# A change to a kernel

A Trainium2 kernel in raw Bass. Each change is traced through the code before it is run; then its result is given, and at the end why.

## The inputs

From the reference program:

~~~python
kernel_name = 'mk_gnn_preln_d1_gnn_r8_57709c'
_drawn_inputs = setup_inputs
def setup_inputs(seed: int=0):
    np.random.seed(seed)
    _w = jnp.asarray
    def _rec_inputs():
        import jax
        import jax.numpy as jnp
        _gk = jax.random.key(seed)
        x = -0.0003713 + 1 * jax.random.normal(jax.random.fold_in(_gk, 1), (12500, 128), jnp.float32)
        src = jax.random.randint(jax.random.fold_in(_gk, 2), (200000,), 0, 12500, jnp.int32)
        dst = jax.random.randint(jax.random.fold_in(_gk, 3), (200000,), 0, 12500, jnp.int32)
        _o = jnp.argsort(dst, stable=True)
        src = src[_o]
        dst = dst[_o]
        return (x, src, dst)
    x, src, dst = _rec_inputs()
    def _L0_gnn_setup():
        import jax, jax.numpy as jnp
        import numpy as np
        N, E, D, H = (12500, 75000, 128, 512)
        key = jax.random.key(seed)
        ks = jax.random.split(key, 9)
        s = 0.05
        return {'z': jax.random.normal(ks[0], (N, D), dtype=jnp.float32), 'edge_index': jax.random.randint(ks[1], (2, E), 0, N, dtype=jnp.int64), 'Wg': jax.random.normal(ks[2], (D, D), dtype=jnp.float32) * s, 'Ws': jax.random.normal(ks[3], (D, D), dtype=jnp.float32) * s, 'bg': jnp.zeros((D,), dtype=jnp.float32), 'W1': jax.random.normal(ks[4], (D, H), dtype=jnp.float32) * s, 'b1': jnp.zeros((H,), dtype=jnp.float32), 'W2': jax.random.normal(ks[5], (H, H), dtype=jnp.float32) * s, 'b2': jnp.zeros((H,), dtype=jnp.float32), 'W3': jax.random.normal(ks[6], (H, D), dtype=jnp.float32) * s, 'b3': jnp.zeros((D,), dtype=jnp.float32)}
    _L0_gnn_all = _L0_gnn_setup()
    _L0_gnn_in = {k: v for k, v in _L0_gnn_all.items() if k in ('Wg', 'Ws', 'bg', 'W1', 'b1', 'W2', 'b2', 'W3', 'b3')}
    del _L0_gnn_all
    return {'x': x, 'src': src, 'dst': dst, 'L0_gnn_Wg': _L0_gnn_in['Wg'], 'L0_gnn_Ws': _L0_gnn_in['Ws'], 'L0_gnn_bg': _L0_gnn_in['bg'], 'L0_gnn_W1': _L0_gnn_in['W1'], 'L0_gnn_b1': _L0_gnn_in['b1'], 'L0_gnn_W2': _L0_gnn_in['W2'], 'L0_gnn_b2': _L0_gnn_in['b2'], 'L0_gnn_W3': _L0_gnn_in['W3'], 'L0_gnn_b3': _L0_gnn_in['b3']}
def setup_inputs(seed=0):
    import zlib
    import numpy as np
    out = dict(_drawn_inputs(seed))
    spreads = {'L0_gnn_bg': (0.0, 0.1),
     'L0_gnn_b1': (0.0, 0.1),
     'L0_gnn_b2': (0.0, 0.1),
     'L0_gnn_b3': (0.0, 0.1)}
    factors = {}
    for name, (base, spread) in spreads.items():
        noise = np.random.default_rng([zlib.crc32(name.encode()), seed]).standard_normal(out[name].shape)
        drawn = base * np.exp(spread * noise) if base else spread * noise
        out[name] = jnp.asarray(drawn.astype(out[name].dtype))
    for name, factor in factors.items():
        out[name] = (out[name] * factor).astype(out[name].dtype)
    return out
~~~

## The kernel

This version passes the check below. Parts that the changes do not touch are left out, as marked.

~~~python
from contextlib import ExitStack
import numpy as np
import concourse.bass as bass
from concourse import mybir
ALU = mybir.AluOpType
ACT = mybir.ActivationFunctionType
AX = mybir.AxisListType
F32 = mybir.dt.float32
F16 = mybir.dt.float16
I32 = mybir.dt.int32
P = 128
ROWS = 16
DVE_ROWS = 2
GT = 8
RG = 8
RING = RG * GT
RW = 258
EARLY_STEPS = 2
BLK = 256
SUB = 128
W = 19
REACH = 21
PB = 31
PERIOD_STEPS = (4, 2, 4) * 6
UT = 36
UCH = 4
CT = UT // UCH
PIECE = 6
WIDEST = 7
WSLOTS = 4
PAIRS_BETWEEN = (1, 1, 2, 1, 1, 2, 1, 2, 1, 1, 2, 1, 1, 2, 1, 2)
ARENA = 29638
SCALE = 1024.0
FAR = 32.0
EPS = 1e-5
def at(eng, sem, value):
    if not isinstance(value, int) or value > 0:
        eng.wait_ge(sem, value)
def wait_alone(eng, sem, value, passed):
    eng.wait_ge(sem, value)
    eng.sem_inc(passed)
def gnn_program(nc, x, src, dst, Wg, Ws, bg, W1, b1, W2, b2, W3, b3, out):
    N, D = x.shape
    E = src.shape[0]
    H = W1.shape[1]
    HC = H // P
    NT = BLK // P
    TILES = -(-E // P)
    BLOCKS = -(-N // BLK)
    SUBS = BLOCKS * NT
    UNITS = BLOCKS - PB
    STEPS = PB * NT
    GROUPS = 2 * STEPS + 1
    CHUNK = P * ROWS
    CHUNKS = N // CHUNK
    REST = N - CHUNKS * CHUNK
    RP, RR = REST // 2, 2
    TC = CHUNKS + 1
    IC = -(-TILES // P)
    STRIP = IC * P
    FULLQ = E // STRIP
    ODD = E % STRIP
    TB = -(-IC // 4)
    PAD_FROM = FULLQ // 32 * 32
    OFF = 2 * N
    MEAN_BUFS = 4
    HI = 8 * CHUNKS + 1
    HG = HI + HI % 2
    PAIRS = -(-HI // 2)
    PIECES = [(a, a + PIECE if a + WIDEST < HI else HI) for a in range(0, HI - 1, PIECE)]
    NP = len(PIECES)
    UT0 = PB * BLK * E // (N * P) - 20
    UC = IC * P - UT0
    assert D == P and ROWS == 2 * GT and UNITS == len(PERIOD_STEPS) and STEPS == EARLY_STEPS + sum(PERIOD_STEPS) and REST <= 2 * P
    assert REST and REST % 2 == 0 and ODD and CHUNKS >= 3 and HI <= P and NP == 2 * WSLOTS and PIECE % 2 == 0
    assert max(hi - lo for lo, hi in PIECES) == WIDEST and PAIRS == 3 + sum(PAIRS_BETWEEN) and len(PAIRS_BETWEEN) == HC * HC
    assert RG == 8 and TILES > 3 * 512 and TILES - 512 * 3 <= 512
    assert 8 * GROUPS - W == 16 * (STEPS - 1) - 16 + REACH
    def window_first(s):
        return 16 * s - 16
    def is_unit(m):
        return m >= PB
    PERIODS, ORDER = [], []
    for n, count in enumerate(PERIOD_STEPS):
        s0 = PERIODS[-1][0][-1] + 1 if PERIODS else EARLY_STEPS
        blocks = [s0 // 2 - 1] + [PB + n - 1] * (n > 0) + [s0 // 2] * (count == 4)
        PERIODS.append((range(s0, s0 + count), blocks))
        ORDER += blocks
    LAST_UNIT, LAST_POOL = len(ORDER), len(ORDER) + 1
    ORDER += [BLOCKS - 1, PB - 1]
    PLACE = {m: k for k, m in enumerate(ORDER)}
    assert sorted(ORDER) == list(range(BLOCKS))
    with ExitStack() as ctx:
        def sb(name, shape, dt):
            return ctx.enter_context(nc.sbuf_tensor(name, shape, dt))
        def sem(name):
            return ctx.enter_context(nc.semaphore(name))
        table = nc.dram_tensor("h_table", (N, 2 * D), F16, kind="Internal").ap()
        codes_dram = nc.dram_tensor("unit_codes", (HI, P), F16, kind="Internal").ap()
        wg = sb("wg", [P, D], F32)
        ws = sb("ws", [P, D], F32)
        w1 = sb("w1", [P, H], F32)
        w2 = sb("w2", [P, HC, H], F32)
        w3 = sb("w3", [P, HC, D], F32)
        bgc = sb("bgc", [P, 1], F32)
        b1c = sb("b1c", [P, HC], F32)
        b2c = sb("b2c", [P, HC], F32)
        b3c = sb("b3c", [P, 1], F32)
        outT = sb("outT", [P, BLK], F32)
        ident = sb("ident", [P, P], F32)
        ident16 = sb("ident16", [P, P], F16)
        iota = sb("iota", [P, BLK], F32)
        ones32 = sb("ones32", [1, P], F32)
        ones16 = sb("ones16", [P, P], F16)
        ones_col = sb("ones_col", [P, 1], F32)
        threshold = sb("threshold", [P, 1], F32)
        base_tab = sb("base_tab", [P, SUBS], F32)
        first_row = sb("first_row", [1, SUBS], F32)
        iota16 = sb("iota16", [P, P], F16)
        node16 = sb("node16", [P, BLK], F16)
        code_ptr = sb("code_ptr", [P, 2], F32)
        before16 = sb("before16", [P, P], F16)
        eps = sb("eps", [P, 1], F32)
        primed = sb("primed", [P, 1], F32)
        dense = sb("dense", [P, (2 * HC + 3) * BLK + NT * D], F32)
        ring = sb("ring", [P, RING * RW], F16)
        ring_tiles = ring[:].rearrange("p (t w) -> p t w", w=RW)
        STAGED = 2 * IC * P
        stage = ring[:, 0:2 * STAGED].bitcast(I32).rearrange("p (k c e) -> p k c e", k=2, c=IC)
        stage_rows = ring[:, 0:2 * STAGED].bitcast(I32).rearrange("p (k e) -> p k e", k=2)
        stagef = ring[:, RING * RW - 2 * STAGED:].bitcast(F32).rearrange("p (k c e) -> p k c e", k=2, c=IC)
        idx_all = sb("idx_all", [P, IC * P], I32)
        dst_all = sb("dst_all", [P, IC * P], F32)
        idx_by_chunk = idx_all[:].rearrange("p (q c) -> p c q", c=IC)
        dst_by_chunk = dst_all[:].rearrange("p (q c) -> p c q", c=IC)
        begun = sb("begun", [P, 1], F32)
        reach_row = dense[0:1, 2 * GT * P:2 * GT * P + SUBS]
        lead_row = sb("lead_row", [1, SUBS], I32)
        unit_reach = sb("unit_reach", [1, UNITS], F32)
        unit_row = sb("unit_row", [1, UNITS], I32)
        general_idx = sb("general_idx", [P, 1], I32)
        counts = sb("counts", [P, SUBS], F32)
        total = sb("total", [P, 1], F32)
        weight = sb("weight", [P, 2], F32)
        sub_share = sb("sub_share", [P, 2], F32)
        high_part = sb("high_part", [P, 2, D], F32)
        unit_weight = sb("unit_weight", [P, NT], F32)
        unit_share = sb("unit_share", [P, NT], F32)
        unit_high = high_part
        mean_rows = sb("mean_rows", [P, MEAN_BUFS + NT, D], F32)
        group_all = sb("group_all", [P, UC], F16)
        code_all = sb("code_all", [P, UC], F16)
        inside = sb("inside", [P, UT], F32)
        outside = sb("outside", [P, UT], F32)
        earlier_sum = outside
        group16 = sb("group16", [P, 2 * UT], F16)
        carry16 = sb("carry16", [P, HG], F16)
        q_sb = sb("q_sb", [P, P], F32)
        qd = sb("qd", [P, HI], F32)
        qlT = sb("qlT", [P, P], F16)
        general = sb("general", [1, 1], I32)
        xin = sb("xin", [P, CHUNKS * ROWS + RR, D], F32)
        tab = xin[:].bitcast(F16)
        arena = sb("arena", [P, ARENA], F16)
        A_LB = HI * RW
        A_COUNT = A_LB + UT * HG
        A_EARLIER = A_COUNT + UT // 2 * HG
        A_PAY = A_EARLIER + UT * UT
        A_OHR = A_PAY + 2 * UT * HI
        A_W = A_OHR + 2 * CT * P
        unit_msgs = arena[:, 0:A_LB].rearrange("p (g w) -> p g w", w=RW)
        codes = arena[:, A_LB:A_LB + HI * P]
        hits = arena[:, A_LB:A_COUNT].rearrange("p (t g) -> p t g", g=HG)
        group_count = arena[:, A_COUNT:A_EARLIER].rearrange("p (t g) -> p t g", g=HG)
        earlier = arena[:, A_EARLIER:A_PAY].rearrange("p (d t) -> p d t", t=UT)
        oh_pay = arena[:, A_PAY:A_OHR].rearrange("p (t k g) -> p t k g", k=2, g=HI)
        group_of = group16[:, UT:2 * UT]
        group_before = bass.AP(tensor=group_of.tensor, offset=0, ap=[group_of.ap[0], [1, UT], [1, UT]])
        oh_rank = arena[:, A_OHR:A_W].rearrange("p (b t w) -> p b t w", b=2, t=CT)
        wide = arena[:, A_W:A_W + WSLOTS * WIDEST * BLK].rearrange("p (s g d) -> p s g d", s=WSLOTS, d=BLK)
        wide_l = arena[:, A_W:A_W + WSLOTS * WIDEST * BLK].rearrange("p (s g j w) -> p s g j w", s=WSLOTS, g=WIDEST, j=2)
        assert HI * P <= A_OHR - A_LB and A_EARLIER - A_LB <= 4 * PIECE * P and A_PAY - A_LB <= 6 * PIECE * P
        assert HG % 2 == 0 and UT % 4 == 0 and HI <= HG
        hval = arena[:, A_OHR:A_OHR + 4 * ROWS * (D + 2)].bitcast(F32).rearrange("p (s r d) -> p s r d", s=2, r=ROWS)
        SPLIT = 2 * UC
        split = [arena[:, k * SPLIT:(k + 1) * SPLIT].bitcast(I32) for k in range(8)]
        norm = arena[:, 0:4 * ROWS * 13].bitcast(F32)
        stats = norm[:, 0:12 * ROWS].rearrange("p (s r k) -> p s r k", s=2, k=6)
        pair_sums = norm[:, 12 * ROWS:16 * ROWS].rearrange("p (s r k) -> p s r k", s=2, k=2)
        apart, variance = (norm[:, k * ROWS:(k + 2) * ROWS].rearrange("p (s r) -> p s r", s=2) for k in (16, 18))
        sdev, scale, shift = (norm[:, k * ROWS:(k + 2) * ROWS].rearrange("p (s r) -> p s r", s=2) for k in (20, 22, 24))
        onehot = sb("onehot", [P, 2, W, P], F16)
        mask = onehot[:].rearrange("p b j w -> p (b j w)")[:, 0:TILES]
        tblk = sb("tblk", [P, 3, NT, 2 * D], F16)
        xblk = sb("xblk", [P, 3, NT, D], F32)
        SLOTS = 3
        h2T = dense[:, 0:HC * BLK].rearrange("p (c n) -> p c n", c=HC)
        h3T = dense[:, HC * BLK:2 * HC * BLK].rearrange("p (c n) -> p c n", c=HC)
        hownT, meanT, h1T = (dense[:, (2 * HC + k) * BLK:(2 * HC + k + 1) * BLK] for k in range(3))
        preT = dense[:, 2 * HC * BLK:(2 * HC + 2) * BLK]
        count = arena[:, 0:2 * BLK].bitcast(F32)
        share = arena[:, 2 * BLK:4 * BLK].bitcast(F32)
        oblk = dense[:, (2 * HC + 3) * BLK:].rearrange("p (t d) -> p t d", t=NT)
        banks = ctx.enter_context(nc.psum_tensor("banks", [P, 8, 512], F32))
        flat_ps = banks[:].rearrange("p b c -> p (b c)")
        seg_ps = [banks[:, b, :] for b in range(2)]
        main_ps = seg_ps[0]
        own_ps = banks[:, 3, 0:BLK]
        mean_ps = banks[:, 3, BLK:2 * BLK]
        pre_ps = banks[:, 3, :]
        out_ps = banks[:, 2, 0:BLK].rearrange("p (t d) -> p t d", t=NT)
        l1_ps = banks[:, 3, 0:BLK]
        l2_ps = [banks[:, 4 + c // 2, (c % 2) * BLK:(c % 2 + 1) * BLK] for c in range(HC)]
        outT_ps = banks[:, 4, 0:BLK]
        l3_ps = [banks[:, 4 + c % 2, (c // 2) * BLK:(c // 2 + 1) * BLK] for c in range(HC)]
        unit_ps = [banks[:, 6 + b, :] for b in range(2)]
        place_ps = banks[:, 1, 0:3 * UT].rearrange("p (k t) -> p k t", k=3)
        rank_ps = banks[:, 1, 3 * UT:4 * UT]
        iota_ps = banks[:, 1, 6 * UT + 2 * W:6 * UT + 2 * W + HG]
        rel_ps = banks[:, 1, 6 * UT:6 * UT + 2 * W].rearrange("p (b j) -> p b j", b=2)
        carry_ps = banks[:, 2, 512 - HI:512]
        q_ps = banks[:, 7, 0:2 * HI]
        qT_ps = banks[:, 7, P:2 * P]
        turn_ps = [banks[:, b, :] for b in (4, 5, 6, 7, 0, 1, 2, 3)]
        first_ps = flat_ps[:, 2 * 512:2 * 512 + TILES]
        begun_ps = banks[0:1, 6, 0:P]
        verdict_ps = banks[0:1, 7, 0:1]
        gen_sum_ps = banks[:, 0, 0:BLK]
# ... lines 229 to 331 left out
        def ring_column(slot):
            if isinstance(slot, int):
                return ring[:, slot * RW:slot * RW + 2 * D + 1]
            return ring[:, bass.ds(slot * RW, 2 * D + 1)]
        def window_slot(q, lead, j):
            if q == 0:
                return j
            first = window_first(q) % RING + j
            if first + REACH < RING:
                return lead + first
            if first >= RING:
                return lead + (first - RING)
            return (lead + first) & (RING - 1)
        def chunk_rows(c):
            if c < CHUNKS:
                return P, ROWS, xin[:, c * ROWS:(c + 1) * ROWS]
            return RP, RR, xin[:, CHUNKS * ROWS:CHUNKS * ROWS + RR]
        def dve_rows(c):
            return max(1, DVE_ROWS * chunk_rows(c)[1] // ROWS)
        def table_whole(eng):
            for s in range(2):
                eng.wait_ge(table_in[s], 16 * ((TC + 1 - s) // 2))
        def over_blocks(eng, step):
            step(0, 0)
            with eng.Fori(1, BLOCKS - 1) as m:
                step(m, m)
            step(BLOCKS - 1, BLOCKS - 1)
        def again_over_blocks(eng, step):
            with eng.Fori(0, BLOCKS - 1) as m:
                step(m, m + BLOCKS)
            step(BLOCKS - 1, 2 * BLOCKS - 1)
        def over_all_tiles(eng, m, step):
            step(0, m * TILES + 1)
            with eng.Fori(1, TILES - 1) as t:
                step(t, m * TILES + t + 1)
            step(TILES - 1, (m + 1) * TILES)
        def is_general(eng):
            eng.wait_ge(general_ready, 1)
            return eng.value_load(general[0:1, 0:1], min_val=0, max_val=1) > 0
        def block_rows(m):
            if isinstance(m, int) and m == BLOCKS - 1:
                left = N - m * BLK
                return [(t, min(P, left - t * P)) for t in range(NT) if left > t * P]
            return None
        def width(m):
            return N - m * BLK if isinstance(m, int) and m == BLOCKS - 1 else BLK
        def slot_use(k):
            return k % SLOTS, k // SLOTS + 1
        def mean_of(m):
            if is_unit(m):
                return unit_mean_done, NT * (m - PB + 1), MEAN_BUFS
            return mean_done, NT * (m + 1), m % 2 * NT
        block = ctx.enter_context(nc.Block())
        @block.sync
        def _(sp):
# ... lines 387 to 393 left out
                            (b1c[:], b1.rearrange("(c p) -> p c", p=P)),
                            (b2c[:], b2.rearrange("(c p) -> p c", p=P)),
                            (b3c[:], b3.rearrange("(p o) -> p o", o=1))):
                sp.dma_start(to, frm, allow_slow_non_contiguous=frm is not W1).then_inc(weights_in, 16)
            for c in range(TC):
                p, rows, _held = chunk_rows(c)
                sp.wait_ge(pair_ready, c + 1)
                sp.dma_start(t_chunk[c] if c < CHUNKS else t_rest, tab[0:p, c * ROWS:c * ROWS + rows]
                             ).then_inc(table_in[c % 2], 16)
            def parts_of(m):
                parts = block_rows(m) or [(0, BLK)]
                return [(t, n, 16 * NT // len(parts)) for t, n in parts]
            def rows(dram, m, t, n):
                if n == BLK:
                    return dram[bass.ds(m * BLK, BLK), :].rearrange("(t p) d -> p t d", t=NT)
                return dram[m * BLK + t * P:m * BLK + t * P + n, :]
            def held(buf, t, n):
                return buf if n == BLK else buf[0:n, t]
            def load_table(m, slot, tsem):
                for t, n, inc in parts_of(m):
                    sp.dma_start(held(tblk[:, slot], t, n), rows(table, m, t, n)).then_inc(tsem, inc)
            def load_x(m, slot, xsem):
                for t, n, inc in parts_of(m):
                    sp.dma_start(held(xblk[:, slot], t, n), rows(x, m, t, n)).then_inc(xsem, inc)
            def store_block(m, k):
                sp.wait_ge(oblk_ready, k + 1)
                for t, n, inc in parts_of(m):
                    sp.dma_start(rows(out, m, t, n), held(oblk, t, n)).then_inc(out_in, inc)
            def load_first(m, slot):
                load_table(m, slot, tblk_in[slot])
                load_x(m, slot, xblk_in[slot])
            def store_and_load(m, k, slot, following):
                if following is not None:
                    sp.wait_ge(pre_turned, k + 1)
                    load_table(following, slot, tblk_in[slot])
                store_block(m, k)
                if following is not None:
                    load_x(following, slot, xblk_in[slot])
            def spread_codes(n):
                sp.wait_ge(qlT_ready, n + 1)
                sp.dma_start(codes_dram, qlT[0:HI]).then_inc(codes_out, 16)
                sp.wait_ge(codes_out, 16 * (n + 1))
                sp.dma_start(codes, codes_dram.rearrange("(o g) w -> o (g w)", o=1).partition_broadcast(P)
                             ).then_inc(codes_in, 16)
            def again(m, k):
                sp.wait_ge(oblk_ready, k)
                load_table(m, 0, gen_tblk_in)
                load_x(m, 0, gen_xblk_in)
                store_block(m, k)
            table_whole(sp)
            def finish_block(k):
                slot, _use = slot_use(k)
                store_and_load(ORDER[k], k, slot, ORDER[k + SLOTS] if k + SLOTS < BLOCKS else None)
            for k in range(SLOTS):
                load_first(ORDER[k], k)
            spread_codes(0)
            for n, (_steps, blocks) in enumerate(PERIODS):
                for m in blocks[:-1]:
                    finish_block(PLACE[m])
                if n < UNITS - 1:
                    spread_codes(n + 1)
                finish_block(PLACE[blocks[-1]])
            finish_block(LAST_UNIT)
            finish_block(LAST_POOL)
            repeat = is_general(sp)
            sp.wait_ge(out_in, 16 * NT * BLOCKS)
            with sp.If(repeat):
                again_over_blocks(sp, again)
                sp.wait_ge(out_in, 2 * 16 * NT * BLOCKS)
        @block.gpsimd
        def _(pool):
            nc.gpsimd.memset(ident[:], 0.0).then_inc(ident_zero, 1)
            pool.wait_ge(ident_zero, 1)
            nc.gpsimd.affine_select(out=ident[:], in_=ident[:], compare_op=ALU.not_equal, fill=1.0, base=0,
                                    pattern=[[-1, P]], channel_multiplier=1).then_inc(ident_ready, 1)
            nc.gpsimd.iota(iota[:], pattern=[[1, BLK]], base=0, channel_multiplier=0,
                           allow_small_or_imprecise_dtypes=True).then_inc(iota_ready, 1)
            pool.wait_ge(ident_ready, 1)
            nc.gpsimd.tensor_copy(ident16[:], ident[:]).then_inc(ident_ready, 1)
            nc.gpsimd.iota(threshold[:], pattern=[[0, 1]], base=0, channel_multiplier=SUB,
                           allow_small_or_imprecise_dtypes=True).then_inc(iota_ready, 1)
            nc.gpsimd.iota(base_tab[:, 0:STEPS], pattern=[[SUB, STEPS]], base=0, channel_multiplier=0,
                           allow_small_or_imprecise_dtypes=True).then_inc(iota_ready, 1)
            nc.gpsimd.iota(base_tab[:, STEPS:SUBS], pattern=[[SUB, SUBS - STEPS]], base=STEPS * SUB - 1, channel_multiplier=0,
                           allow_small_or_imprecise_dtypes=True).then_inc(iota_ready, 1)
            nc.gpsimd.iota(first_row[:], pattern=[[16, SUBS]], base=-15, channel_multiplier=0,
                           allow_small_or_imprecise_dtypes=True).then_inc(iota_ready, 1)
            table_whole(pool)
            pool.wait_ge(turned, 2 * TB)
            pool.wait_ge(idx_turned, TB)
            def gather_group(g):
                for j in range(GT):
                    nc.gpsimd.indirect_dma_start(
                        out=ring_tiles[:, g % RG * GT + j, 0:2 * D], out_offset=None, in_=table,
                        in_offset=bass.IndirectOffsetOnAxis(ap=idx_all[:, g * GT + j:g * GT + j + 1], axis=0),
                    ).then_inc(gathered[g % RG], 16)
            for pair in range(GROUPS // 2):
                if pair >= RG // 2:
                    wait_alone(pool, seg_done, pair - 2, issuing)
                gather_group(2 * pair)
                gather_group(2 * pair + 1)
            wait_alone(pool, seg_done, GROUPS // 2 - 2, issuing)
            gather_group(GROUPS - 1)
            with pool.If(is_general(pool)):
                def gather_tile(t, n):
                    wait_alone(pool, gen_idx_ready, n, issuing)
                    nc.gpsimd.indirect_dma_start(
                        out=ring_tiles[:, 0, 0:2 * D], out_offset=None, in_=table,
                        in_offset=bass.IndirectOffsetOnAxis(ap=general_idx[:, 0:1], axis=0),
                    ).then_inc(gen_gathered, 16)
                with pool.Fori(0, BLOCKS) as m:
                    pool.sem_inc(gen_counting)
                    over_all_tiles(pool, m, gather_tile)
                    wait_alone(pool, gen_seg, (m + 1) * TILES, issuing)
                    pool.inc_swdge_sem([gen_gathered], [16 * TILES], mode="sub")
        @block.tensor
        def _(pe):
            pe.wait_ge(ident_ready, 1)
            for b in range(2 * TB):
                k, c0 = b // TB, b % TB * 4
                pe.wait_ge(stage_cast, k + 1)
                for c in range(c0, min(c0 + 4, IC)):
                    mm = nc.tensor.transpose(turn_ps[b][:, (c - c0) * P:(c - c0 + 1) * P],
                                             stagef[:, k, c, :], ident[:])
                mm.then_inc(turned, 1)
            pe.wait_ge(idx_turned, TB)
            pe.wait_ge(dst_turned, TB)
            pe.wait_ge(consts_ready, 1)
            for c0 in range(0, TILES, 512):
                n = min(512, TILES - c0)
                mm = nc.tensor.matmul(first_ps[:, c0:c0 + n], ones32[:], dst_all[0:1, c0:c0 + n], start=True, stop=True)
            mm.then_inc(first_spread, 1)
            pe.wait_ge(begun_ready, 1)
            nc.tensor.matmul(begun_ps, begun[:], ident[:], start=True, stop=True).then_inc(begun_turned, 1)
            def begin_sums(s):
                at(pe, mean_done, s)
                for g in range(2 * s + 1 if s else 0, 2 * s + 3):
                    pe.wait_ge(gathered[g % RG], 16 * GT * (g // RG + 1))
                pe.wait_ge(onehot_ready, s + 1)
                if s == 0:
                    return None
                return pe.value_load(lead_row[0:1, s:s + 1], min_val=0, max_val=REACH)
            def sum_tiles(s, lead, tiles):
                for j in tiles:
                    mm = nc.tensor.matmul(main_ps[:, 0:2 * D + 1], onehot[:, s % 2, j, :],
                                          ring_column(window_slot(s, lead, j)), start=(j == 0), stop=(j == W - 1))
                    if j == W - 1:
                        mm.then_inc(seg_done, 1)
            def segment(s):
                sum_tiles(s, begin_sums(s), range(W))
            def some(total, of, part):
                return range(total * part // of, total * (part + 1) // of)
            def turn_own(slot):
                for t in range(NT):
                    for half in range(2):
                        mm = nc.tensor.matmul(own_ps[:, t * P:(t + 1) * P], tblk[:, slot, t, half * D:(half + 1) * D],
                                              ident16[:], start=(half == 0), stop=(half == 1))
                return mm
            def turn_rows(k, slot, use, means, mean_count, buf):
                at(pe, pre_ready, k)
                pe.wait_ge(tblk_in[slot], 16 * NT * use)
                turn_own(slot)
                pe.wait_ge(means, mean_count)
                for t in range(NT):
                    mm = nc.tensor.transpose(mean_ps[:, t * P:(t + 1) * P], mean_rows[:, buf + t, :], ident[:])
                mm.then_inc(pre_turned, 1)
            def turn(k):
                slot, use = slot_use(k)
                turn_rows(k, slot, use, *mean_of(ORDER[k]))
            def carry_groups(n):
                pe.wait_ge(group_count_ready, n + 1)
                at(pe, oblk_ready, PLACE[PERIODS[n - 1][1][0]] if n else 0)
                for t in range(UT // 4):
                    mm = nc.tensor.matmul(carry_ps, before16[:], group_count[:, t, 0:HI], start=(t == 0), stop=(t == UT // 4 - 1))
                mm.then_inc(carry_done, 1)
# ... lines 569 to 577 left out
            def turn_codes(n):
                pe.wait_ge(q_ready, n + 1)
                nc.tensor.transpose(qT_ps, q_sb[:], ident[:]).then_inc(qT_done, 1)
# ... lines 581 to 613 left out
            def layer1(m, k, again=False):
                w = width(m)
                pe.wait_ge(pre_ready, k + 1)
                nc.tensor.matmul(l1_ps[:, 0:w], ws[:], hownT[:, 0:w], start=True, stop=False)
                if again:
                    pe.wait_ge(gen_mean_ready, k - BLOCKS + 1)
                nc.tensor.matmul(l1_ps[:, 0:w], wg[:], meanT[:, 0:w], start=False, stop=True).then_inc(l1_done, 1)
# ... lines 621 to 655 left out
            def turn_out(k, carried=0):
                pe.wait_ge(outT_ready, k + 1)
                at(pe, oblk_ready, k)
                at(pe, carry_taken, carried)
                for t in range(NT):
                    mm = nc.tensor.transpose(out_ps[:, t], outT[:, t * P:(t + 1) * P], ident[:])
                mm.then_inc(l4_done, 1)
# ... lines 663 to 685 left out
            def first_layers(m, k):
                layer1(m, k)
                layer2(m, k)
            def last_layers(m, k):
                layer3(m, k)
                layer4(k)
            def layers_and_segment(k, following, step, carried=0):
                lead = begin_sums(step)
                layer4(k, lambda q: sum_tiles(step, lead, [q]))
                sum_tiles(step, lead, range(HC, 12))
                turn_out(k, carried)
                layer2(following, k + 1, lambda c: sum_tiles(step, lead, range(12 + 2 * c, min(14 + 2 * c, W))))
# ... lines 698 to 706 left out
                def beside_first(slot):
                    sum_tiles(steps[0], lead, range(min(2 * slot, W), min(2 * slot + 2, W)))
                    if slot == 9 and not last:
                        carry_groups(n + 1)
                    if slot == HC * HC - 1 and n:
                        turn(k + 1)
                    pr = 3 + sum(PAIRS_BETWEEN[:slot])
                    gather_pairs(n, range(pr, pr + PAIRS_BETWEEN[slot]))
# ... lines 715 to 745 left out
                    def beside_third(slot):
                        nonlocal lead
                        if slot == 3:
                            lead = begin_sums(steps[3])
                        if slot >= 4:
                            sum_tiles(steps[3], lead, some(W, 12, slot - 4))
# ... lines 752 to 754 left out
                    def beside_short(slot):
                        if slot == 9:
                            place_chunk(n + 1, 0)
                            place_chunk(n + 1, 1)
# ... lines 759 to 786 left out
            turn(LAST_POOL)
            layer1(PB - 1, LAST_POOL)
            pe.wait_ge(total_ready, 1)
            nc.tensor.matmul(verdict_ps, total[:], ones_col[:], start=True, stop=True).then_inc(verdict_turned, 1)
            layer2(PB - 1, LAST_POOL)
            last_layers(PB - 1, LAST_POOL)
            turn_out(LAST_POOL)
            with pe.If(is_general(pe)):
# ... lines 795 to 800 left out
        def _(act):
# ... lines 802 to 806 left out
            def norm_sdev(c):
                s = c % 2
                p, rows, _held = chunk_rows(c)
                act.wait_ge(moments_done, c + 1)
                nc.scalar.activation(sdev[0:p, s, 0:rows], variance[0:p, s, 0:rows], ACT.Sqrt,
                                     bias=eps[0:p, 0:1], scale=1 / (D * SCALE ** 2)).then_inc(sdev_ready, 1)
# ... lines 813 to 826 left out
            def cast_stage():
                for k, s in enumerate((src_in, dst_in)):
                    act.wait_ge(s, 32)
                    nc.scalar.copy(stagef[:, k], stage[:, k]).then_inc(stage_cast, 1)
            def take_dst():
                for q in range(TB):
                    n = min(4, IC - 4 * q)
                    act.wait_ge(turned, TB + q + 1)
                    nc.scalar.copy(dst_by_chunk[:, 4 * q:4 * q + n],
                                   turn_ps[TB + q][:, 0:n * P].rearrange("p (c q) -> p c q", c=n)).then_inc(dst_turned, 1)
                act.wait_ge(dst_turned, TB)
# ... lines 838 to 851 left out
            def take_rows(k):
                act.wait_ge(pre_turned, k + 1)
                nc.scalar.mul(preT, pre_ps, 1 / SCALE).then_inc(pre_ready, 1)
            def take_own(k):
                act.wait_ge(pre_turned, k + 1)
                nc.scalar.mul(hownT, own_ps, 1 / SCALE).then_inc(pre_ready, 1)
            def after_layer1(m, k):
                w = width(m)
                act.wait_ge(l1_done, k + 1)
                nc.scalar.activation(h1T[:, 0:w], l1_ps[:, 0:w], ACT.Relu, bias=bgc[:, 0:1]).then_inc(h1_ready, 1)
            def after_layer2(m, k):
                w = width(m)
                for c in range(HC):
                    if c % 2 == 0:
                        act.wait_ge(l2_done, HC // 2 * k + c // 2 + 1)
                    nc.scalar.activation(h2T[:, c, 0:w], l2_ps[c][:, 0:w], ACT.Tanh, bias=b1c[:, c:c + 1]
                                         ).then_inc(h2_ready, 1)
            def after_layer3(m, k, cs=range(HC)):
                w = width(m)
                for c in cs:
                    act.wait_ge(l3_done, HC * k + c + 1)
                    nc.scalar.activation(h3T[:, c, 0:w], l3_ps[c][:, 0:w], ACT.Tanh, bias=b2c[:, c:c + 1]
                                         ).then_inc(h3_ready, 1)
            def take_out(k):
                act.wait_ge(outT_done, k + 1)
                at(act, l4_done, k)
                nc.scalar.activation(outT[:], outT_ps, ACT.Identity, bias=b3c[:, 0:1]).then_inc(outT_ready, 1)
            def first_layers(m, k):
                take_rows(k)
                after_layer1(m, k)
                after_layer2(m, k)
# ... lines 883 to 891 left out
            def take_carry(n):
                act.wait_ge(carry_done, n + 1)
                at(act, picked_ready, 2 * n)
                nc.scalar.copy(carry16[:, 0:HI], carry_ps).then_inc(carry_taken, 1)
            def take_q(n):
                act.wait_ge(q_done, UCH * (n + 1))
                at(act, qd_held, n)
                nc.scalar.copy(q_sb[:, 0:2 * HI], q_ps).then_inc(q_ready, 1)
            def take_codes(n):
                act.wait_ge(qT_done, n + 1)
                at(act, codes_out, 16 * n)
                nc.scalar.copy(qlT[:], qT_ps).then_inc(qlT_ready, 1)
# ... lines 904 to 956 left out
            take_out(LAST_UNIT)
            first_layers(PB - 1, LAST_POOL)
            after_layer3(PB - 1, LAST_POOL)
            take_out(LAST_POOL)
            def again(m, k):
                take_own(k)
                after_layer1(m, k)
                after_layer2(m, k)
                after_layer3(m, k)
                take_out(k)
            with act.If(is_general(act)):
                again_over_blocks(act, again)
        @block.vector
        def _(dve):
            nc.vector.memset(stage_rows[PAD_FROM:P, 0], 0).then_inc(stage_padded, 1)
            nc.vector.memset(stage_rows[PAD_FROM:P, 1], OFF).then_inc(stage_padded, 1)
            nc.vector.memset(eps[:], EPS / SCALE ** 2)
            nc.vector.memset(ones32[:], 1.0)
            nc.vector.memset(ones_col[:], 1.0)
            nc.vector.memset(q_sb[:], 0.0)
            nc.vector.memset(ones16[:], 1.0).then_inc(consts_ready, 1)
            def norm_stats(c):
                s = c % 2
                p, rows, held = chunk_rows(c)
                dve.wait_ge(x_in[c], 16)
                for r in range(rows):
                    ins = nc.vector.bn_stats(stats[0:p, s, r], held[0:p, r])
                ins.then_inc(stats_done, 1)
                dve.wait_ge(stats_done, c + 1)
                halves = [stats[0:p, s, 0:rows, k:k + 2] for k in (1, 4)]
                nc.vector.tensor_tensor(pair_sums[0:p, s, 0:rows], halves[0], halves[1], ALU.add)
                nc.vector.tensor_tensor(apart[0:p, s, 0:rows], halves[0][:, :, 0], halves[1][:, :, 0], ALU.subtract
                                        ).then_inc(spread_done, 1)
                dve.wait_ge(spread_done, 2 * c + 1)
                nc.vector.scalar_tensor_tensor(out=variance[0:p, s, 0:rows], in0=apart[0:p, s, 0:rows], scalar=D / 4.0,
                                               in1=apart[0:p, s, 0:rows], op0=ALU.mult, op1=ALU.mult).then_inc(spread_done, 1)
                dve.wait_ge(spread_done, 2 * c + 2)
                nc.vector.tensor_tensor(variance[0:p, s, 0:rows], variance[0:p, s, 0:rows], pair_sums[0:p, s, 0:rows, 1], ALU.add
                                        ).then_inc(moments_done, 1)
            def norm_shift(c):
                s = c % 2
                p, rows, held = chunk_rows(c)
                dve.wait_ge(sdev_ready, c + 1)
                nc.vector.reciprocal(scale[0:p, s, 0:rows], sdev[0:p, s, 0:rows]).then_inc(scale_done, 1)
                dve.wait_ge(scale_done, c + 1)
                nc.vector.scalar_tensor_tensor(out=shift[0:p, s, 0:rows], in0=pair_sums[0:p, s, 0:rows, 0],
                                               scalar=-0.5, in1=scale[0:p, s, 0:rows],
                                               op0=ALU.mult, op1=ALU.mult).then_inc(shift_ready, 1)
                dve.wait_ge(shift_ready, c + 1)
                for r in range(dve_rows(c)):
                    ins = nc.vector.tensor_scalar(hval[0:p, s, r, 0:D], held[0:p, r], scale[0:p, s, r:r + 1],
                                                  shift[0:p, s, r:r + 1], ALU.mult, ALU.add)
                ins.then_inc(dve_scaled, 1)
            def norm_low(c):
                s = c % 2
                p, rows, _held = chunk_rows(c)
                dve.wait_ge(high_ready, c + 1)
                nc.vector.scalar_tensor_tensor(out=tab[0:p, c * ROWS:c * ROWS + rows, D:2 * D],
                                               in0=hval[0:p, s, 0:rows, 0:D],
                                               scalar=0.0, in1=tab[0:p, c * ROWS:c * ROWS + rows, 0:D],
                                               op0=ALU.max, op1=ALU.subtract).then_inc(pair_ready, 1)
            def take_idx():
                for q in range(TB):
                    n = min(4, IC - 4 * q)
                    dve.wait_ge(turned, q + 1)
                    nc.vector.tensor_copy(idx_by_chunk[:, 4 * q:4 * q + n],
                                          turn_ps[q][:, 0:n * P].rearrange("p (c q) -> p c q", c=n)).then_inc(idx_turned, 1)
                dve.wait_ge(idx_turned, TB)
            def count_ring():
                dve.wait_ge(turned, 2 * TB)
                nc.vector.memset(ring_tiles[:, :, 2 * D:2 * D + 1], 1.0)
            def make_bases():
                dve.wait_ge(iota_ready, 5)
                nc.vector.tensor_copy(iota16[:], iota[:, 0:P])
                nc.vector.tensor_scalar(node16[:], iota[:], 1.0, None, ALU.add)
                nc.vector.tensor_scalar(code_ptr[:, 0:1], threshold[:], 1.0 / SUB, 1.0, ALU.mult, ALU.add
                                        ).then_inc(base_made, 1)
                dve.wait_ge(base_made, 1)
                nc.vector.tensor_scalar(code_ptr[:, 1:2], code_ptr[:, 0:1], float(P), None, ALU.add)
                nc.vector.memset(group16[:, 0:UT], -1.0)
                nc.vector.memset(carry16[:], 0.0)
                nc.vector.tensor_scalar(before16[:], node16[:, 0:P], code_ptr[:, 0:1], None, ALU.is_gt
                                        ).then_inc(base_made, 1)
                dve.wait_ge(base_made, 2)
            def take_windows():
                dve.wait_ge(first_spread, 1)
                dve.wait_ge(iota_ready, 5)
                nc.vector.tensor_scalar(mask, first_ps, threshold[:, 0:1], None, ALU.is_lt).then_inc(mask_ready, 1)
                dve.wait_ge(mask_ready, 1)
                nc.vector.tensor_reduce(begun[:], mask, AX.X, ALU.add).then_inc(begun_ready, 1)
            def take_leads():
                dve.wait_ge(begun_turned, 1)
                nc.vector.tensor_tensor(reach_row, begun_ps[:, 0:SUBS], first_row[:], ALU.subtract
                                        ).then_inc(reach_ready, 1)
                nc.vector.tensor_scalar(unit_reach[:], begun_ps[:, STEPS:SUBS:NT], float(1 + UT0), 0.0,
                                        ALU.subtract, ALU.max).then_inc(reach_ready, 1)
                dve.wait_ge(reach_ready, 2)
                nc.vector.tensor_scalar(unit_row[:], unit_reach[:], float(UC - UT), None, ALU.min
                                        ).then_inc(lead_ready, 1)
                nc.vector.tensor_scalar(lead_row[:], reach_row, 0.0, float(REACH), ALU.max, ALU.min
                                        ).then_inc(lead_ready, 1)
                dve.wait_ge(lead_ready, 2)
                read_unit_lead(0)
            def split_sources():
                sources = idx_all[:, UT0:UT0 + UC]
                high, row, late, half, tenth, odd, part, code = split
                nc.vector.tensor_scalar(high, sources, 11, 3, ALU.logical_shift_right, ALU.logical_shift_left)
                nc.vector.tensor_scalar(row, sources, 15, 1, ALU.bitwise_and, ALU.logical_shift_right)
                nc.vector.tensor_scalar(late, sources, CHUNKS * CHUNK, 0, ALU.subtract, ALU.max)
                nc.vector.tensor_scalar(odd, sources, 1, 7, ALU.bitwise_and, ALU.logical_shift_left)
                nc.vector.tensor_scalar(part, sources, 4, P - 1, ALU.logical_shift_right, ALU.bitwise_and
                                        ).then_inc(split_done, 1)
                dve.wait_ge(split_done, 1)
                nc.vector.tensor_scalar(half, late, 1, None, ALU.logical_shift_right)
                nc.vector.tensor_scalar(tenth, late, 4, None, ALU.logical_shift_right)
                nc.vector.tensor_tensor(high, high, row, ALU.add)
                nc.vector.tensor_tensor(code, odd, part, ALU.add).then_inc(split_done, 1)
                dve.wait_ge(split_done, 2)
                nc.vector.tensor_scalar(group_all[:], high, HI - 1, None, ALU.min)
                nc.vector.tensor_tensor(row, half, tenth, ALU.subtract).then_inc(split_done, 1)
                dve.wait_ge(split_done, 3)
                nc.vector.scalar_tensor_tensor(out=code_all[:], in0=code, scalar=1.0, in1=row, op0=ALU.add, op1=ALU.add
                                               ).then_inc(split_done, 1)
                dve.wait_ge(split_done, 4)
            def spread_onehot(s, dsts):
                b = s % 2
                held = rel_ps[:, b]
                at(dve, onehot_ready, s - 1)
                nc.vector.tensor_scalar(held, dsts, base_tab[:, s:s + 1], None, ALU.subtract).then_inc(rel_held, 1)
                dve.wait_ge(rel_held, s + 1)
                nc.vector.tensor_tensor(onehot[:, b], iota16[:].unsqueeze(1).to_broadcast([P, W, P]),
                                        held.unsqueeze(2).to_broadcast([P, W, P]), ALU.is_equal
                                        ).then_inc(onehot_ready, 1)
            leads, unit_leads = {}, {}
            def read_lead(s):
                leads[s] = dve.value_load(lead_row[0:1, s:s + 1], min_val=0, max_val=REACH)
            def read_unit_lead(n):
                unit_leads[n] = dve.value_load(unit_row[0:1, n:n + 1], min_val=0, max_val=UC - UT)
            def make_onehot(s):
                spread_onehot(s, dst_all[:, bass.ds(leads[s] + window_first(s), W)] if s else dst_all[:, 0:W])
                if s + 1 < STEPS:
                    read_lead(s + 1)
            def finish(s):
                b = s % 2
                high, low, number = main_ps[:, 0:D], main_ps[:, D:2 * D], main_ps[:, 2 * D:2 * D + 1]
                dve.wait_ge(seg_done, s + 1)
                nc.vector.tensor_copy(counts[:, s:s + 1], number)
                nc.vector.tensor_scalar(weight[:, b:b + 1], number, 1.0, None, ALU.max
                                        ).then_inc(weight_ready, 1)
                dve.wait_ge(weight_ready, s + 1)
                nc.vector.reciprocal(sub_share[:, b:b + 1], weight[:, b:b + 1]).then_inc(sub_share_ready, 1)
                dve.wait_ge(sub_share_ready, s + 1)
                nc.vector.tensor_scalar(high_part[:, b], high, sub_share[:, b:b + 1], None, ALU.mult
                                        ).then_inc(high_part_ready, 1)
                dve.wait_ge(high_part_ready, s + 1)
                if s >= MEAN_BUFS:
                    dve.wait_ge(pre_turned, PLACE[(s - MEAN_BUFS) // NT] + 1)
                nc.vector.scalar_tensor_tensor(out=mean_rows[:, s % MEAN_BUFS], in0=low, scalar=sub_share[:, b:b + 1],
                                               in1=high_part[:, b], op0=ALU.mult, op1=ALU.add).then_inc(mean_done, 1)
            def place_edges(n):
                lead = unit_leads[n]
                at(dve, wide_ready, 2 * NP * (n - 1) + WSLOTS)
                at(dve, oh_rank_ready, UCH * n)
                nc.vector.tensor_copy(place_ps[:, 1], code_all[:, bass.ds(lead, UT)])
                nc.vector.tensor_scalar(place_ps[:, 2], dst_all[:, bass.ds(lead + UT0, UT)],
                                        base_tab[:, (n + PB) * NT:(n + PB) * NT + 1], -FAR, ALU.subtract, ALU.max
                                        ).then_inc(unit_placed, 1)
                dve.wait_ge(unit_placed, 4 * n + 1)
                nc.vector.tensor_scalar(inside[:], place_ps[:, 2], 1.0, float(BLK), ALU.max, ALU.min
                                        ).then_inc(unit_placed, 1)
                dve.wait_ge(unit_placed, 4 * n + 2)
                nc.vector.scalar_tensor_tensor(out=outside[:], in0=place_ps[:, 2], scalar=float(BLK) + FAR, in1=inside[:],
                                               op0=ALU.min, op1=ALU.subtract).then_inc(unit_placed, 1)
                dve.wait_ge(unit_placed, 4 * n + 3)
                nc.vector.scalar_tensor_tensor(out=group_of, in0=outside[:], scalar=512.0,
                                               in1=group_all[:, bass.ds(lead, UT)], op0=ALU.mult, op1=ALU.add
                                               ).then_inc(unit_placed, 1)
                dve.wait_ge(unit_placed, 4 * n + 4)
# ... lines 1135 to 1139 left out
            def count_groups(n):
                half, quarter = UT // 2, UT // 4
                at(dve, carry_done, n)
                nc.vector.tensor_tensor(group_count, hits[:, 0:half], hits[:, half:UT], ALU.add).then_inc(halves_counted, 1)
                dve.wait_ge(halves_counted, n + 1)
                nc.vector.tensor_tensor(group_count[:, 0:quarter], group_count[:, 0:quarter], group_count[:, quarter:half], ALU.add
                                        ).then_inc(group_count_ready, 1)
# ... lines 1147 to 1160 left out
            def load_edges(n):
                at(dve, wide_ready, 2 * NP * (n - 1) + NP)
                for k in range(2):
                    ins = nc.vector.tensor_tensor(oh_pay[:, :, k], hits[:, :, 0:HI],
                                                  place_ps[:, 1 + k].unsqueeze(2).to_broadcast([P, UT, HI]), ALU.mult)
                ins.then_inc(oh_pay_ready, 1)
                dve.wait_ge(oh_pay_ready, n + 1)
# ... lines 1168 to 1180 left out
            def spread_ranks(n, chunks):
                for c in chunks:
                    at(dve, q_done, UCH * n + max(c - 1, 0))
                    nc.vector.tensor_tensor(oh_rank[:, c % 2], iota16[:].unsqueeze(1).to_broadcast([P, CT, P]),
                                            rank_ps[:, c * CT:(c + 1) * CT].unsqueeze(2).to_broadcast([P, CT, P]),
                                            ALU.is_equal).then_inc(oh_rank_ready, 1)
            def take_wide(n, p):
                if p < WSLOTS:
                    at(dve, sum_done, NP * (n - 1) + WSLOTS + p + 1)
                elif p < NP + WSLOTS:
                    dve.wait_ge(pair_done, PAIRS * n + -(-PIECES[p - WSLOTS][1] // 2))
                else:
                    dve.wait_ge(sum_done, NP * n + p - WSLOTS - NP + 1)
# ... lines 1194 to 1204 left out
            def match_nodes(n, pieces):
                for p in pieces:
                    lo, hi = PIECES[p]
                    take_wide(n, NP + p)
                    for g in range(lo, hi):
                        ins = nc.vector.tensor_scalar(wide[:, (NP + p) % WSLOTS, g - lo], node16[:], qd[:, g:g + 1], None,
                                                      ALU.is_equal)
                    ins.then_inc(wide_ready, 1)
            def take_nodes(n):
                dve.wait_ge(q_ready, n + 1)
                at(dve, wide_ready, 2 * NP * n)
                nc.vector.tensor_copy(qd[:], q_sb[:, HI:2 * HI]).then_inc(qd_held, 1)
                dve.wait_ge(qd_held, n + 1)
            def finish_unit(n):
                dve.wait_ge(sum_done, NP * (n + 1))
                for h in range(NT):
                    high, low, number = (unit_ps[h][:, 0:D], unit_ps[h][:, D:2 * D], unit_ps[h][:, 2 * D:2 * D + 1])
                    nc.vector.tensor_copy(counts[:, (n + PB) * NT + h:(n + PB) * NT + h + 1], number)
                    nc.vector.tensor_scalar(unit_weight[:, h:h + 1], number, 1.0, None, ALU.max
                                            ).then_inc(unit_weight_ready, 1)
# ... lines 1225 to 1230 left out
                    if h == 0 and n:
                        dve.wait_ge(pre_turned, PLACE[PB + n - 1] + 1)
                    nc.vector.scalar_tensor_tensor(out=mean_rows[:, MEAN_BUFS + h], in0=low, scalar=unit_share[:, h:h + 1],
                                                   in1=unit_high[:, h], op0=ALU.mult, op1=ALU.add
# ... lines 1235 to 1244 left out
            def residual(k):
                slot, use = slot_use(k)
                dve.wait_ge(xblk_in[slot], 16 * NT * use)
                add_residual(k, slot)
            def add_residual(k, slot):
                dve.wait_ge(l4_done, k + 1)
                at(dve, out_in, 16 * NT * k)
                nc.vector.tensor_tensor(oblk[:], out_ps, xblk[:, slot], ALU.add).then_inc(oblk_ready, 1)
            def step(s):
                finish(s)
                if s + 2 < STEPS:
                    make_onehot(s + 2)
# ... lines 1257 to 1321 left out
            nc.vector.memset(unit_msgs[:, :, 2 * D:2 * D + 1], 1.0).then_inc(base_made, 1)
            nc.vector.tensor_copy(iota_ps, iota[:, 0:HG]).then_inc(base_made, 1)
            dve.wait_ge(base_made, 4)
            place_edges(0)
# ... lines 1326 to 1346 left out
            with dve.If(is_general(dve)):
                def spread_tile(t, n):
                    nc.vector.tensor_copy(general_idx[:, 0:1], idx_all[:, bass.ds(t, 1)]).then_inc(gen_idx_ready, 1)
                    nc.vector.tensor_scalar(onehot[:, 0, 0:NT, :].rearrange("p t w -> p (t w)"), iota[:],
                                            dst_all[:, bass.ds(t, 1)], None, ALU.is_equal
                                            ).then_inc(gen_onehot, 1)
                    wait_alone(dve, gen_seg, n, dve_passed)
                def general_block(m, k):
                    over_all_tiles(dve, m, spread_tile)
                    mean(m, k, gen_sum_ps, gen_count_ps)
                    dve.wait_ge(gen_onehot, (m + 1) * TILES)
                    nc.vector.tensor_scalar(dst_all[:], dst_all[:], float(BLK), None, ALU.subtract
                                            ).then_inc(gen_moved, 1)
                    dve.wait_ge(gen_moved, m + 1)
# ... lines 1361 to 1363 left out
_INS = ['x', 'src', 'dst', 'L0_gnn_Wg', 'L0_gnn_Ws', 'L0_gnn_bg', 'L0_gnn_W1', 'L0_gnn_b1',
        'L0_gnn_W2', 'L0_gnn_b2', 'L0_gnn_W3', 'L0_gnn_b3']
def kernel(**inputs):
# ... lines 1367 to 1370 left out
    for name in _INS:
        a = np.ascontiguousarray(inputs[name])
        arrays[f"in_{name}_dram"] = a
        args.append(nc.dram_tensor(f"in_{name}_dram", a.shape, mybir.dt.from_np(a.dtype), kind="ExternalInput").ap())
    args.append(nc.dram_tensor("out_0_dram", tuple(inputs['x'].shape), F32, kind="ExternalOutput").ap())
# ... lines 1376 to 1379 left out
~~~

## The check

Each version is built for the chip and then run in the instruction-level simulator with its race detector on. The run must end, and the outputs must be finite and agree with the reference within bounds. A version can fail by a data race, a semaphore race, a deadlock, NaN or inf, wrong values, a read of memory that it has not written, or a refusal by the build. The simulator fills memory that was never written with NaN and refuses most reads of bytes that still belong to an earlier tile. The race detector takes semaphore waits and drains, with what follows from them, as order. Queue order serves between TensorE's matmuls and transposes, except in the row-tile case below; on another engine it does not order a compute instruction's write after an earlier compute instruction's read, whatever the distance. It also counts as data races, when nothing orders them, two engines on one PSUM bank and 32-partition quadrant, reads included; two matmuls from different row tiles of one tiling mode into one bank and quadrant; and two Pool instructions in which different Q7 cores both read or both write the same 16 partitions, the cores being counted from each operand's start partition. A wait on an engine's compute instruction covers its earlier compute instructions. Most reads of SBUF or PSUM bytes last written under another tensor's name are refused, padding included.

## Change 1, to the kernel above

~~~diff
--- before.py
+++ after.py
@@ -20,8 +20,8 @@
 SUB = 128
 W = 19
 REACH = 21
-PB = 31
-PERIOD_STEPS = (4, 2, 4) * 6
+PB = 30
+PERIOD_STEPS = (4, 2, 4, 2, 4, 2, 4, 2, 4, 2, 4, 2, 4, 2, 4, 2, 4, 2, 4)
 UT = 36
 UCH = 4
 CT = UT // UCH
~~~

### Trace

1. The diff has one hunk.
   - `PB` goes from 31 to 30. It feeds UNITS, STEPS, GROUPS, UT0, UC, `base_tab`, `first_row` use, `unit_row`, `group_all`, `code_all`, `split`, ring groups and PLACE.
   - `PERIOD_STEPS` becomes 19 entries, ten 4s and nine 2s. It feeds PERIODS, ORDER and the block slots.

2. Constants. N=12500 gives BLOCKS=49 and SUBS=98. UNITS=49-30=19, which equals the entry count. STEPS=60 and 2+40+18=60. GROUPS=121; `8 * GROUPS - W` is 968-19=949, and 16*59-16+21=949. HI=49, NP=8 and PAIRS=25 do not contain PB. Every printed assert on these holds.

3. Does ORDER still hold each block once? n=0 has s0=2, blocks [0,1]. n=1 has s0=6, [2,30]. n=2 has s0=8, [3,31,4]. n=3 has s0=12, [5,32]. n=18 has s0=56, [27,47,28]. Then 48 and 29 follow. LAST_UNIT=47 and LAST_POOL=48, so the set is 0..48 and the sorted assert holds.

4. Do the units still cover their edges? UT0=960-20=940, UC=1664-940=724. `begun_ps[:, STEPS:SUBS:NT]` is 60:98:2, 19 columns for `unit_reach` [1,19]. Unit 0 begins near tile 960, so its lead is near 19, above zero by far more than the sorted draw's spread of about two tiles. Block 48 begins near 1536, lead near 595, under the cap UC-UT=688. At the cap, the slice ends at 688+940+36=1664, the width of `dst_all`. A block has about 32 tiles, inside UT=36. Bases split at column 60 with `STEPS * SUB - 1`, matching `(n + PB) * NT`.

5. Does the ring overwrite early? Pair p replaces tiles 16p-64..16p-49 after `seg_done` reaches p-2, when step p-3 is done; step p-2 starts at 16p-48. The last group is 120, ring slots 0..7, replacing tiles 896..903. Its wait is `GROUPS // 2 - 2`=58, so step 57 (starting at 896) is finished. Step 59 waits for groups 119 and 120. Its window starts at 928, slot 32; `(lead + first) & (RING - 1)` handles the wrap. No cycle: group 120 needs step 57, not step 59.

6. Does the general branch now meet group 120 in slot 0? Its gather writes `ring_tiles[:, 0, ...]`, but only behind `gen_idx_ready`, raised in the vector engine's tail. With random sorted edges within the windows, `general` should be 0. A group of 256 sources gets about 84 of a unit's 4096 edges, well below 128 ranks.

7. Does the larger `split` run into a neighbour? SPLIT=1448, eight pieces end at column 11584. A_LB=49*258=12642, so they stay inside `unit_msgs`, away from `hval` at A_OHR=20166. The last split read is covered by `dve.wait_ge(split_done, 4)` before the memset of the count column. A_W+7168=29638 equals ARENA, unchanged.

8. Is there space? Growth is 64 bytes each in `group_all` and `code_all`, 4 each in `unit_reach` and `unit_row`. Printed tensors in bytes: weights, biases and constants through `primed` 18768; `dense` 12288, `ring` 33024, `idx_all` and `dst_all` 13312, making 77392; small tensors through `unit_share` 2004; `mean_rows` 3072; `group_all` and `code_all` 2896; `inside` through `general` 1500; `xin` 50176; arena 59276; `onehot` 9728; `tblk` and `xblk` 6144. The total is 212188. The Trainium skill's SBUF page gives about 208 KiB usable, 212992. That leaves 804 bytes; rounding each to 32 bytes adds about 740, giving 212928, still 64 below. Tight, and unseen allocations would matter, but none is printed.

9. Can the new rhythm deadlock? Formerly 4,2,4,4,2,4; now 4,2,4,2. The opening 4,2,4 and closing 2,4 are unchanged, and both transitions 4→2 and 2→4 occurred before. Each period starts with block s0/2-1, so the lag between steps and blocks does not accumulate. `finish` waits on PLACE[(s-4)//2]+1: at s=8 that is PLACE[2]+1=3, block 2 heading period 1. At s=12, block 4 has place 6, closing period 2; at s=59, block 27 heads period 18. The body of `period` is partly left out, as are `place_chunk` and `layer2`; nothing printed looks at the next period's count.

10. Slots: k%3 depends only on place, and `load_table` into a slot waits on `pre_turned` k+1, `load_x` on `oblk_ready` k+1. `codes_out` and `wide_ready` counts run with n up to 18 in the same forms.

11. Nothing printed breaks. The riskiest new access is group 120's gather into slots 0..7, closed by the `seg_done` wait of 58. Remaining risk is the 64-to-804-byte SBUF margin and the unseen `period`. The forecast is a pass.

Verdict before the run: it passes the check (chance of passing: 82 in 100).

### Result

The version was refused by the build.

~~~text
AssertionError: ran out of SBUF while allocating tensor xblk (dt.float32[128, 3, 2, 128]); need 3072B, have 2976B (base=226368, top=229344)
  line 1376, in kernel: gnn_program(nc, *args)
  line 195, in gnn_program: xblk = sb("xblk", [P, 3, NT, D], F32)
  line 95, in sb: return ctx.enter_context(nc.sbuf_tensor(name, shape, dt))
~~~

## Trying a fix

The allocator stops at `xblk`: it needs 3072B and has 2976B between base=226368 and top=229344, a shortage of 96B. `PB = 30` lowers `UT0` from 972 to 940, so `UC = IC*P - UT0` grows from 692 to 724, and `group_all` and `code_all` take 64B more each, 128B together. Step 8 counted this growth but put the total below the limit. A repair must free at least 96B without shortening the units' reach. `UC` is the place: it runs to column 1664, while only `TILES` = 1563 columns hold edges. Ending at 1581 gives `UC` = 641 and a cap `UC - UT` of 605, above block 48's lead near 595, so the windows should stay where they are.

~~~diff
--- before.py
+++ after.py
@@ -71,5 +71,5 @@
     NP = len(PIECES)
     UT0 = PB * BLK * E // (N * P) - 20
-    UC = IC * P - UT0
+    UC = TILES + UT // 2 - UT0
     assert D == P and ROWS == 2 * GT and UNITS == len(PERIOD_STEPS) and STEPS == EARLY_STEPS + sum(PERIOD_STEPS) and REST <= 2 * P
     assert REST and REST % 2 == 0 and ODD and CHUNKS >= 3 and HI <= P and NP == 2 * WSLOTS and PIECE % 2 == 0
~~~

Each table falls from 1448 to 1282 bytes; with rounding to 32 bytes the two free about 320, against 96 missing. `xblk` is the last printed SBUF tensor. The `split` pieces shrink to 1282 columns, still even for `bitcast`, and end at 10256. Column 1581 lies inside the filled 1664. What remains is a left-out use of `UC`, or a fault in the unseen `period` with 19 units that the refused build hid. Chance of passing: 85 in 100.

The patched version passed the check.

The run confirms that the patch cures the fault for the check, with nothing run on a chip; it also clears the 19-unit `period`, part of it left out. Recounted, the padded tables free 320 bytes, 224 beyond the shortage. Given up are the columns from 1581 to 1663 in both tables, which hold no edges. `unit_reach`, scratch like `reach_row`, could likely move into `dense` instead, freeing exactly 96.

## Why change 1 failed

The rule is that every SBUF tensor held at the same time takes its size on each partition, padded up to the next one's start, and the sum, together with what the builder holds itself, must not pass the builder's exact top. Padding goes by 32 bytes, as inferred, so each table grew from 1408 to 1472. Before the change `xblk` fitted with, by this reckoning, 32 bytes over: that narrow room was all that protected the allocation. `unit_reach` and `unit_row` stay at 96 padded and cost nothing.

On a chip. The build refuses this version, so no program exists and nothing reaches a chip.

The trace in hindsight. Step 8 went wrong. Its sums hold: 212188 raw, 212928 padded. The error was the limit. It took the skill's "about 208 KiB usable" as exactly 212992 bytes and accepted "still 64 below" as room. The message shows a top 32 bytes under 224 KiB, and the base holds 128 bytes beyond the 16 KiB scratch and the padded tensors, which look like the builder's own. Those 160 bytes turn 64 spare into 96 short.

Step 11's "Nothing printed breaks" fell with it. Step 8 also left a risk with unseen allocations, and step 11 carried a margin of 64 to 804 bytes. Every `sb(` call up to `xblk` is printed, and 804 ignored the padding that step 8 had itself applied.

The printed code did show the danger: the padded growth is 128 bytes, twice the margin found, so the earlier kernel had at most 192 bytes spare by the same sum. An approximate limit cannot settle a margin that small. The counts of steps 2 to 5 recheck; the patched version shows no fault in the new period rhythm or the ring.

To carry over. When a constant change enlarges SBUF tensors in a nearly full kernel, add up the padded sizes and compare the padded growth with the spare room. A margin of tens of bytes against the skill's approximate 208 KiB is no evidence of a fit, because the builder's exact limit can be lower.
